# A change to a kernel

A Trainium2 kernel in raw Bass. Each change is traced through the code before it is run; then its result is given, and at the end why.

## The inputs

From the reference program:

~~~python
kernel_name = 'mk_flamingo_gated_d1_seqx_r2_0bf9e9'
~~~

The reference program's inputs, by name, type and shape:

~~~text
x: float32 [16, 256, 1024]
ctx_512: float32 [16, 256, 256]
g_xattn: float32 [1]
g_ffn: float32 [1]
L0_ffn_w_cls: float32 [64, 1024]
L0_ffn_bias: float32 [64]
L0_ffn_w_gate_up: float32 [32, 1024, 1024]
L0_ffn_w_down: float32 [32, 512, 1024]
~~~

## The kernel

This version passes the check below. Parts that the changes do not touch are left out, as marked.

~~~python
from contextlib import ExitStack
import concourse.bass as bass
from concourse import mybir
F32 = mybir.dt.float32
F16 = mybir.dt.float16
I32 = mybir.dt.int32
U32 = mybir.dt.uint32
ALU = mybir.AluOpType
ACT = mybir.ActivationFunctionType
AXX = mybir.AxisListType.X
P = 128
D = 32
G = 4
KV = 8
NH = G * KV
S = 256
T2 = S // P
H = NH * D
KB = H // P
NROUTED = 32
NALL = 64
TOPK = 8
CAP = 512
CT = CAP // P
# ... lines 25 to 29 left out
XS_SCALE = 64.0
C_SCALE = 16.0
W_SCALE = 256.0
A_SCALE = 32.0
M_SCALE = 32768.0
VW = 2 * D
# ... lines 36 to 41 left out
Y_BANK = (4, 0, 2, 4)
FREE = 2
Y_FREE = 8
class Tally:
    def __init__(self, engine, sem, base=0):
        self.engine, self.sem, self.base, self.n = engine, sem, base, 0
    def add(self, instruction):
# ... lines 49 to 51 left out
    def wait(self, value=None):
# ... lines 53 to 55 left out
def gated_block_kernel(nc, x, ctx_512, g_xattn, g_ffn, w_cls, bias, w_gate_up, w_down, out, nb=16, ne=NROUTED):
    ntok = nb * S
    x_v = x.rearrange("b (t p) h -> b p t h", p=P)
    c_v = ctx_512.rearrange("b (t p) h -> b p t h", p=P)
    o_v = out.rearrange("b (t p) h -> b p t h", p=P)
# ... lines 61 to 69 stand in the diff
        stack = [whole]
        def sb(name, shape, dt=F32):
            return stack[-1].enter_context(nc.sbuf_tensor(name, shape, dt))
        def sem(name):
# ... lines 74 to 79 stand in the diff
        stack.append(first)
        x1 = sb("x1", [P, T2, H])
        xq = sb("xq", [P, T2, H])
        qf = sb("qf", [P, 2, 2, S])
        qh = sb("qh", [P, 2, 4, S], F16)
        ql = sb("ql", [P, 2, 4, S], F16)
        cx = sb("cx", [P, T2, KV, D])
        kd = sb("kd", [P, T2, KV, 96], F16)
        qs = sb("qs", [98, 2, NH, S], F16)
        ks = sb("ks", [98, 2, KV, S], F16)
        prob = sb("prob", [P, 8, G * S])
        xr = sb("xr", [P, T2, H])
        xn = sb("xn", [P, T2, H])
        vf = sb("vf", [P, 2, T2, KV, VW])
        ot = sb("ot", [P, 2, G // 2, S])
        mx = sb("mx", [P, T2, NH])
        mpair = sb("mpair", [P, 2, T2, 2, NH // 2], F16)
# ... lines 97 to 105 stand in the diff
        rstd = sb("rstd", [P, 2, T2])
        nmr = sb("nmr", [P, 2, T2])
        half = sb("half", [P, T2])
        recip = sb("recip", [P, T2, G])
        gates = sb("gates", [P, 2])
        tgate = sb("tgate", [P, 2])
# ... lines 112 to 118 stand in the diff
        slot0 = sb("slot0", [P, NROUTED])
        token = sb("token", [P, T2, TOPK])
        lg = sb("lg", [P, T2, NALL])
        lmax = sb("lmax", [P, T2])
        lneg = sb("lneg", [P, T2])
        lexp = sb("lexp", [P, T2, NALL])
        lsum = sb("lsum", [P, T2])
        lrec = sb("lrec", [P, T2])
        score = sb("score", [P, T2, NALL])
        biased = sb("biased", [P, T2, NALL])
# ... lines 129 to 131 left out
        left = sb("left", [P, T2, NALL])
        mask = sb("mask", [P, T2, NALL], F16)
        wsel = sb("wsel", [P, T2, NALL])
# ... lines 135 to 143 left out
        pick = sb("pick", [P, 2, T2, TOPK, NROUTED])
        picked = sb("picked", [P, 2, T2 * TOPK])
# ... lines 146 to 159 stand in the diff
        sg = sb("sg", [P, 2, CAP])
        a32 = sb("a32", [P, 2, CAP])
        apair = sb("apair", [P, 2, FB, CAP], F16)
        ys = sb("ys", [P, CT, H])
        ps_s = psum[:, 0:2, :]
        ps_t = psum[:, 2:4, :]
        ps_v = psum[:, 4, :].rearrange("p (u s) -> p u s", u=G // 2)
        ps_o = psum[:, 6, :].rearrange("p (t g d) -> p t g d", t=T2, g=G)
        X_BANK = (5, 7)
# ... lines 169 to 180 stand in the diff
        slots_in = [sem("slots_in0"), sem("slots_in1")]
        gslots_in = [sem("gslots_in0"), sem("gslots_in1")]
        xg_clear = sem("xg_clear")
        gathered = sem("gathered")
        first_in = [sem(f"first_in{c}") for c in range(CT)]
# ... lines 186 to 190 left out
        setup_dve = sem("setup_dve")
        setup_act = sem("setup_act")
        wc_t = sem("wc_t")
# ... lines 194 to 202 left out
        x_free = [sem("x_free0"), sem("x_free1")]
# ... lines 204 to 206 left out
        t_full, t_free = sem("t_full"), sem("t_free")
        v_full, v_free = sem("v_full"), sem("v_free")
# ... lines 209 to 215 stand in the diff
        stage1 = sem("stage1")
        wgu_hi, wgu_lo = sem("wgu_hi"), sem("wgu_lo")
        wdn_hi, wdn_lo = sem("wdn_hi"), sem("wdn_lo")
        gt_full, gt_free = sem("gt_full"), sem("gt_free")
# ... lines 220 to 223 left out
        def on(b, lag):
            return not isinstance(b, int) or 0 <= b + lag < nb
        def at_step(b, n):
            return isinstance(b, int) and b == n
        def fills_of(step):
            lag = {"K": 1, "Q": 2, "M": 1, "X": -2, "L": -2, "C": -2}
# ... lines 230 to 246 left out
        def x_bank(name, b):
            n = nth_fill(b, name) if isinstance(b, int) else nth_fill(2, name)
            return n % 2
# ... lines 250 to 255 left out
        def step_r(b, name):
            return b + 1 if name == "X0" else b + 2
# ... lines 258 to 286 left out
        def _(sp):
            sp.dma_start(gates[:, 0:1], g_xattn.rearrange("(a b) -> a b", a=1).to_broadcast([P, 1])).then_inc(small_in, 16)
            sp.dma_start(gates[:, 1:2], g_ffn.rearrange("(a b) -> a b", a=1).to_broadcast([P, 1])).then_inc(small_in, 16)
            sp.dma_start(bias_b[:], bias.rearrange("(a b) -> a b", a=1).to_broadcast([P, NALL])).then_inc(small_in, 16)
            sp.dma_start(wcraw, w_cls).then_inc(small_in, 16)
# ... lines 292 to 313 left out
            def maxima_rows(b, par, hf):
                fs = step_p(b, f"M{hf}")
                sp.wait_ge(x_free[x_bank(f"M{hf}", fs)], before(f"M{hf}", fs) + 1)
                hs = hf * NH // 2
                for part in range(2):
                    sp.dma_start(qs[96 + part:97 + part, par, hs:hs + NH // 2, :],
                                 mrow[16 * part:16 * part + 16, hf, :]).then_inc(mrow_in[hf], 16)
            def load_r(b):
                if not is_first(b):
                    sp.wait_ge(x2_ready, b)
                sp.dma_start(xr[:], x_v[b]).then_inc(xr_in, 16)
# ... lines 325 to 333 stand in the diff
                if on(b, 0):
                    maxima_rows(b, par, 1)
# ... lines 336 to 345 left out
                if on(b, 3):
                    load_c(b + 3)
# ... lines 348 to 354 stand in the diff
                    for i in range(4):
                        weights(0, i)
                if at_step(b, nb):
                    sp.wait_ge(t_full, 32 * nb)
                    for i in range(4, CHUNKS):
                        weights(0, i)
            def weights(e, i):
# ... lines 362 to 366 left out
                if i < FB:
                    for h in range(2):
                        sp.dma_start(wraw[:, i, h * HALF:(h + 1) * HALF].rearrange("p (k f) -> p k f", k=KB),
# ... lines 370 to 374 left out
            def get_slots(e, par):
                if not (isinstance(e, int) and e < 2):
                    sp.wait_ge(added, 16 * CT * (e - 1))
# ... lines 378 to 380 left out
            loops(sp, step)
            for half_out in lists_out:
# ... lines 383 to 389 stand in the diff
                elif not (isinstance(e, int) and e < 2):
                    sp.wait_ge(gathered, 16 * CT * (e - 2))
# ... lines 392 to 395 left out
            def step2(e, par, last):
                if is_first(e):
                    first_wait(sp)
                if not last:
# ... lines 400 to 403 left out
                if not last:
# ... lines 405 to 408 left out
            sp.wait_ge(added, 16 * CT * ne)
        @block.gpsimd
        def _(pool):
# ... lines 412 to 417 left out
            pool.memset(ident[:], 0.0).then_inc(consts, 1)
# ... lines 419 to 441 left out
            def carry_wait(n):
                pool.wait_ge(pool_order, n0 + n)
                pool.tensor_tensor(spare[:, 2:3], spare[:, 3:4], spare[:, 3:4], ALU.mult).then_inc(pool_order, 1)
            def power(which, n):
                pool.wait_ge(var_ready, n)
                pool.tensor_tensor(rstd[:, which], veps[:, which], half[:], ALU.pow).then_inc(rstd_ready, 1)
# ... lines 448 to 451 left out
            def low_q(b, k):
                taken, n = q_taken(b, f"Q{k}")
                pool.wait_ge(taken, n)
                pool.tensor_tensor(ql[:, k // 2, 2 * (k % 2):2 * (k % 2) + 2], qf[:, k % 2],
                                   qh[:, k // 2, 2 * (k % 2):2 * (k % 2) + 2], ALU.subtract).then_inc(qlo_ready, 1)
# ... lines 457 to 474 left out
            def step(b, par):
                for kv in range(KV):
# ... lines 477 to 485 left out
                    if kv == 3 and at_step(b, nb):
                        scatter(b - 3, 1 - par, 10, T2 * TOPK)
                    elif kv >= 3 and on(b, -3) and not at_step(b, nb):
                        if kv > 3 and not early(b):
                            paced(b, kv, kv if on(b, -4) else kv - 3)
                        if at_step(b, nb - 1) or early(b):
# ... lines 492 to 501 left out
            for half_out in lists_out:
# ... lines 503 to 509 stand in the diff
            def gather(e, par):
                pool.wait_ge(gslots_in[par], 8 * e + 16 if par == 0 else 8 * (e + 1))
                if not is_first(e):
                    pool.wait_ge(gt_full, 8 * e)
# ... lines 514 to 520 stand in the diff
                pool.wait_ge(slots_in[par], 8 * e + 16 if par == 0 else 8 * (e + 1))
                if not is_first(e):
                    pool.wait_ge(added, 16 * CT * e)
                for i, c in enumerate(BLOCK_ORDER):
                    pool.wait_ge(y_free, 8 * e + 2 * (i + 1) + Y_FREE)
                    carry_wait((CT + 1) * e + i + 3 - (max(0, e + 3 - ne) if isinstance(e, int) else 0))
                    pool.indirect_dma_start(
                        out=o_rows, out_offset=bass.IndirectOffsetOnAxis(ap=slots[:, par, c, 0:1].bitcast(U32), axis=0),
                        in_=ys[:, c, :], in_offset=None, bounds_check=ntok - 1, oob_is_err=False,
                        compute_op=ALU.add).then_inc(added, 16)
            def step2(e, par, last):
                if not isinstance(e, int) or e + 2 < ne:
                    gather(e + 2, par)
                add(e, par, last)
# ... lines 535 to 537 left out
            pool.wait_ge(added, 16 * CT * ne)
        @block.scalar
# ... lines 540 to 546 stand in the diff
                    act.wait_ge(nmr_ready, nth_norm1(b))
                    if not is_first(b):
                        act.wait_ge(x_full, of_q(b - 1, "Q3"))
                act.activation(xq[:, t], x1[:, t], ACT.Identity, scale=rstd[:, 0, t:t + 1],
                               bias=nmr[:, 0, t:t + 1]).then_inc(xq_ready, 1)
            def hi_k(b):
# ... lines 553 to 555 left out
                for c in (0, 2):
                    act.activation(kd[:, :, :, c * D:(c + 1) * D], cx[:], ACT.Copy, scale=C_SCALE).then_inc(khi_ready, 1)
            def hi_x(b, t):
                if t == 0:
# ... lines 560 to 569 stand in the diff
                act.activation(ks[0:96, par, 4 * u:4 * u + 4, :].rearrange("p k s -> p (k s)"), ps_x16[x][0:96, :],
                               ACT.Copy).then_inc(x_free[x], 1)
            def q_stack(b, k):
# ... lines 573 to 577 left out
                x = x_bank(f"Q{k}", b - 2)
                rows = ps_x[x].rearrange("p (k s) -> p k s", k=2)
                act.activation(qh[:, k // 2, 2 * (k % 2):2 * (k % 2) + 2], rows, ACT.Copy)
                act.activation(qf[:, k % 2], rows, ACT.Copy).then_inc(x_free[x], 1)
            def m_rows(b, hf):
# ... lines 583 to 585 left out
                x = x_bank(f"M{hf}", step_p(b, f"M{hf}"))
                act.activation(mrow[:, hf, :], ps_x16[x][0:32, 0:S], ACT.Copy).then_inc(x_free[x], 1)
# ... lines 588 to 600 stand in the diff
                    act.wait_ge(v_full, 8 * b + kv - 3)
                for pr in range(2):
                    act.wait_ge(t_full, 32 * b + 4 * kv + 2 * tt + pr + 1)
                    act.activation(prob[:, u, 512 * pr:512 * pr + 512], ps_t[:, pr], ACT.Exp,
                                   scale=1.0 / (XS_SCALE * C_SCALE * float(D) ** 0.5)).then_inc(t_free, 1)
            def take_heads(b, kv):
# ... lines 607 to 610 left out
                act.activation(ot[:, kv % 2], ps_v, ACT.Copy).then_inc(v_free, 1)
            def gu_hi(e, j, h):
# ... lines 613 to 616 left out
                act.activation(wgu[:, j % 2, h, 0], wraw[:, j, h * HALF:(h + 1) * HALF], ACT.Copy,
                               scale=W_SCALE).then_inc(wgu_hi, 1)
            def dn_hi(e, n2):
                act.wait_ge(w_in[FB + n2], 32 * (e + 1))
                if not is_first(e):
                    act.wait_ge(y_full, 8 * e)
                act.activation(wdn[:, n2, 0], wraw[:, FB + n2], ACT.Copy, scale=W_SCALE).then_inc(wdn_hi, 1)
# ... lines 624 to 660 left out
            act.wait_ge(lexp_ready, 2 * nb)
            act.activation(tgate[:, 0:1], tgate[:, 1:2], ACT.Copy).then_inc(stage1, 1)
            act.wait_ge(stage1, 4)
            act.activation(tgate[:, 0:1], tgate[:, 1:2], ACT.Copy).then_inc(y_free, Y_FREE)
            def silu(e, j):
                n = FB * e + j
                act.wait_ge(gu_full, 2 * n + 1)
                act.wait_ge(a32_ready, n - 1 + FREE)
                act.activation(sg[:, j % 2], ps_gu[:, j % 2, 0], ACT.Silu, scale=1.0 / (XS_SCALE * W_SCALE)).then_inc(sg_ready, 1)
            def act_hi(e, j):
                n = FB * e + j
                act.wait_ge(a32_ready, n + 1 + FREE)
                if not is_first(e) and j == 0:
                    act.wait_ge(y_full, 8 * e)
                act.activation(apair[:, 0, j], a32[:, j % 2], ACT.Copy).then_inc(ahi_ready, 1)
            def y_out(e, par, i, n2):
                c = BLOCK_ORDER[i]
                act.wait_ge(y_full, 8 * e + 2 * i + n2 + 1)
                if not is_first(e) and i == 0 and n2 == 0:
# ... lines 680 to 685 stand in the diff
                    for h in range(2):
                        if h == 1:
# ... lines 688 to 690 left out
                        elif not last:
                            gu_hi(e + 1, j - 2, h)
                    if j < 2:
                        dn_hi(e, j)
# ... lines 695 to 701 stand in the diff
            setup = Tally(dve, dve_order)
# ... lines 703 to 718 stand in the diff
                for t in range(T2):
                    for c in range(2):
                        tally.add(dve.bn_stats(stats[:, which, t, c], src[:, t, 512 * c:512 * c + 512]))
                tally.wait()
                carry_wait(tally)
                for t in range(T2):
                    tally.add(dve.bn_aggr(mv[:, which, t], stats[:, which, t]))
                tally.wait()
                scale = XS_SCALE ** -2
                dve.tensor_scalar(veps[:, which], mv[:, which, :, 1], scale, LN_EPS * scale, ALU.mult, ALU.add).then_inc(var_ready, 1)
            def norm_shift(which, n):
                dve.wait_ge(rstd_ready, n)
                dve.scalar_tensor_tensor(out=nmr[:, which], in0=mv[:, which, :, 0], scalar=-1.0, in1=rstd[:, which],
                                         op0=ALU.mult, op1=ALU.mult).then_inc(nmr_ready, 1)
# ... lines 733 to 735 left out
            def low_k(b):
                dve.wait_ge(khi_ready, 2 * b + 2)
                dve.scalar_tensor_tensor(out=kd[:, :, :, D:2 * D].rearrange("p t k d -> p (t k) d"),
                                         in0=cx[:].rearrange("p t k d -> p (t k) d"), scalar=C_SCALE,
                                         in1=kd[:, :, :, 0:D].rearrange("p t k d -> p (t k) d"),
                                         op0=ALU.mult, op1=ALU.subtract).then_inc(kd_ready, 1)
            def maxima(b, kv, t):
                for pr in range(2):
# ... lines 744 to 748 left out
                    dve.tensor_reduce(mx[:, t, h:h + 5:4], ps_s[:, pr].rearrange("p (h s) -> p h s", h=2),
                                      AXX, ALU.max).then_inc(s_free, 1)
            def max_pairs(b, hf, tally):
# ... lines 752 to 755 left out
                link(dve.tensor_scalar(mpair[:, hf, :, 0, :], src, -1.0 / M_SCALE, None, ALU.mult), tally)
                dve.scalar_tensor_tensor(out=mpair[:, hf, :, 1, :], in0=src, scalar=-1.0 / M_SCALE,
                                         in1=mpair[:, hf, :, 0, :], op0=ALU.mult, op1=ALU.subtract).then_inc(mpair_ready, 1)
            def heads_out(b, kv, tally):
                dve.wait_ge(o_full, 8 * b + kv + 1)
                link(dve.reciprocal(recip[:], ps_o[:, :, :, D]), tally)
                dve.tensor_tensor(at[:, :, G * kv:G * kv + G, :], ps_o[:, :, :, 0:D],
                                  recip[:].unsqueeze(3).to_broadcast([P, T2, G, D]), ALU.mult).then_inc(o_free, 1)
            def residual(b, tally):
                dve.wait_ge(xr_in, 16 * (b + 1))
# ... lines 766 to 791 stand in the diff
                link(dve.reciprocal(lrec[:], lsum[:]), tally)
                link(dve.tensor_tensor(score[:], lexp[:], bc(lrec[:].unsqueeze(2), [P, T2, NALL]), ALU.mult), tally)
                link(dve.tensor_tensor(biased[:], score[:], bc(bias_b[:].unsqueeze(1), [P, T2, NALL]), ALU.add), tally)
                carry_wait(tally)
                for t in range(T2):
                    tally.add(dve.max(top[:, t], biased[:, t]))
                tally.wait()
                carry_wait(tally)
                for t in range(T2):
                    tally.add(dve.max_index(topi[:, t], top[:, t], biased[:, t]))
                    tally.add(dve.match_replace(left[:, t], top[:, t], biased[:, t], -1e30))
                tally.wait()
                dve.tensor_tensor(mask[:], left[:], biased[:], ALU.not_equal).then_inc(mask_ready, 1)
                tally.add(dve.tensor_copy(topf[:], topi[:]))
# ... lines 806 to 823 left out
            def positions(b, tally):
                x = x_bank("C", step_r(b, "C"))
                dve.wait_ge(x_full, of_r(b, "C"))
                px = ps_x[x][:, 0:3 * NROUTED].rearrange("p (t e) -> p t e", t=3)
                link(dve.tensor_tensor(pos[:], px[:, 0:2], bc(carry[:].unsqueeze(1), [P, T2, NROUTED]), ALU.add), tally)
                dve.tensor_tensor(carry[:], px[:, 2], carry[:], ALU.add).then_inc(x_free[x], 1)
# ... lines 830 to 837 left out
            def entries_b(b, par, tally):
# ... lines 839 to 845 left out
                dve.tensor_scalar(token[:], token[:], float(S), None, ALU.add).then_inc(entry_ready, 1)
# ... lines 847 to 855 left out
            def gu_lo(e, j, h):
                dve.wait_ge(wgu_hi, 2 * FB * e + 2 * j + h + 1)
                dve.scalar_tensor_tensor(out=wgu[:, j % 2, h, 1], in0=wraw[:, j, h * HALF:(h + 1) * HALF], scalar=W_SCALE,
                                         in1=wgu[:, j % 2, h, 0], op0=ALU.mult, op1=ALU.subtract).then_inc(wgu_lo, 1)
            def dn_lo(e, n2):
                dve.wait_ge(wdn_hi, 2 * e + n2 + 1)
                dve.scalar_tensor_tensor(out=wdn[:, n2, 1], in0=wraw[:, FB + n2], scalar=W_SCALE, in1=wdn[:, n2, 0],
                                         op0=ALU.mult, op1=ALU.subtract).then_inc(wdn_lo, 1)
            def step(b, par):
# ... lines 865 to 870 left out
                for kv in range(KV):
# ... lines 872 to 877 left out
                        entries_a(b - 3, tally)
                    if kv == 3 and on(b, -1):
# ... lines 880 to 887 stand in the diff
                    if kv >= 3 and on(b, 0):
                        heads_out(b, kv - 3, tally)
# ... lines 890 to 898 left out
                        max_pairs(b + 1, 0, tally)
                    if kv == 4 and on(b, 2):
# ... lines 901 to 908 stand in the diff
                        router_w(b - 2, tally)
                    if kv >= 4 and at_step(b, nb + 2):
                        gu_lo(0, (kv - 4) // 2, kv % 2)
                    if kv == 0 and at_step(b, nb + 1):
                        dve.wait_ge(v_full, 8 * nb)
                        dve.memset(xg[:], 0.0).then_inc(xg_clear, 1)
                tally.close(own(b))
            loops(dve, step, mybir.EngineType.DVE)
            dve.wait_ge(x_free[x_bank("C", nb + 1)], before("C", nb + 1) + 1)
            dve.tensor_copy(filled[:], carry[0:1, :]).then_inc(filled_set, 1)
            dve.memset(spare[:, 4:5], 0.0).then_inc(stage1, 1)
            dve.memset(spare[:, 0:1], 0.0).then_inc(a32_ready, FREE)
# ... lines 921 to 930 stand in the diff
                dve.wait_ge(sg_ready, n + 1)
                if not (isinstance(n, int) and n < 2):
                    dve.wait_ge(alo_ready, n - 1)
                dve.scalar_tensor_tensor(out=a32[:, j % 2], in0=ps_gu[:, j % 2, 1],
                                         scalar=A_SCALE / (XS_SCALE * W_SCALE), in1=sg[:, j % 2],
                                         op0=ALU.mult, op1=ALU.mult).then_inc(a32_ready, 1)
            def act_lo(e, j):
                n = FB * e + j
                dve.wait_ge(ahi_ready, n + 1)
                dve.tensor_tensor(apair[:, 1, j], a32[:, j % 2], apair[:, 0, j], ALU.subtract).then_inc(alo_ready, 1)
            def step2(e, par, last):
                for j in range(FB):
                    gate_up(e, j)
                    for h in range(2):
# ... lines 945 to 948 left out
                        elif not last:
# ... lines 950 to 952 left out
                if not last:
# ... lines 954 to 957 left out
            loops2(dve, step2)
# ... lines 959 to 973 stand in the diff
                    pe.wait_ge(x_free[x_bank(name, b)], n)
                return ps_x16[x_bank(name, b)]
            def k_transpose(b, u):
                pe.wait_ge(kd_ready, b + 1)
                px = take_bank(f"K{u}", b - 1)
                for k in range(4):
                    for t in range(T2):
                        mm = pe.transpose(px[0:96, k * S + t * P:k * S + (t + 1) * P], kd[:, t, 4 * u + k, 0:96], ident[:])
                mm.then_inc(x_full, 1)
            def q_transpose(b, k):
                if k == 0:
                    pe.wait_ge(xq_ready, 2 * (b + 1))
                take_bank(f"Q{k}", b - 2)
                px = ps_x[x_bank(f"Q{k}", b - 2)]
                for i in range(2):
                    for t in range(T2):
                        mm = pe.transpose(px[:, (2 * i + t) * P:(2 * i + t + 1) * P],
                                          xq[:, t, (2 * k + i) * P:(2 * k + i + 1) * P], identf[:])
                mm.then_inc(x_full, 1)
            def m_transpose(b, hf):
                pe.wait_ge(mpair_ready, 2 * b + hf + 1)
                px = take_bank(f"M{hf}", step_p(b, f"M{hf}"))
                for t in range(T2):
                    mm = pe.transpose(px[0:32, t * P:(t + 1) * P], mpair[:, hf, t].rearrange("p a h -> p (a h)"), ident[:])
                mm.then_inc(x_full, 1)
            def scores(b, par, kv, t):
                if kv % 4 == 0 and t == 0:
                    u = kv // 4
                    pe.wait_ge(q_in[u], 192 * (b + 1))
                    pe.wait_ge(x_free[x_bank(f"K{u}", b - 1)], before(f"K{u}", b - 1) + 1)
                for pr in range(2):
# ... lines 1005 to 1007 left out
                    for i in range(2):
                        h = head(kv, 2 * pr + i)
                        mm = pe.matmul(ps_s[:, pr, i * S:(i + 1) * S], qs[0:96, par, h, t * P:(t + 1) * P],
                                       ks[0:96, par, kv, :], start=True, stop=True)
                    mm.then_inc(s_full, 1)
# ... lines 1013 to 1022 left out
            def values(b, par, kv, u):
# ... lines 1024 to 1030 left out
                for tt in range(2):
                    for i in range(2):
                        g = 2 * u + i
                        mm = pe.matmul(ps_v[VW * i:VW * (i + 1), u, :], vf[:, par, tt, kv, :],
                                       prob[:, (2 * kv + tt) % 8, g * S:(g + 1) * S], start=(tt == 0), stop=(tt == 1))
                if u == 1:
                    mm.then_inc(v_full, 1)
            def o_transpose(b, kv):
# ... lines 1039 to 1042 left out
                for t in range(T2):
                    for u in range(G // 2):
                        mm = pe.transpose(ps_o[:, t, 2 * u:2 * u + 2, :].rearrange("p g d -> p (g d)"),
                                          ot[:, kv % 2, u, t * P:(t + 1) * P], identf[:])
# ... lines 1047 to 1056 stand in the diff
                    pe.wait_ge(x_free[x_bank(name, b + 2)], before(name, b + 2) + 1)
# ... lines 1058 to 1068 stand in the diff
                take_bank("C", b + 2)
                px = ps_x[x_bank("C", b + 2)]
                m0, m1 = mask[:, 0, 0:NROUTED], mask[:, 1, 0:NROUTED]
                n = NROUTED
                pe.matmul(px[:, 0:n], tri[:], m0, start=True, stop=True)
                pe.matmul(px[:, n:2 * n], ones[:], m0, start=True, stop=False)
                pe.matmul(px[:, n:2 * n], tri[:], m1, start=False, stop=True)
                pe.matmul(px[:, 2 * n:3 * n], ones[:], m0, start=True, stop=False)
                pe.matmul(px[:, 2 * n:3 * n], ones[:], m1, start=False, stop=True).then_inc(x_full, 1)
# ... lines 1078 to 1118 left out
                        x_transpose(b - 1, 0)
            loops(pe, step, mybir.EngineType.PE)
# ... lines 1121 to 1134 stand in the diff
                pe.wait_ge(gt_free, 8 * e + 2 * nt + FREE)
                pe.wait_ge(a32_ready, n - 1 + FREE)
                pe.wait_ge(y_free, 8 * e - 4 + 2 * s + Y_FREE)
                for h in range(2):
                    pe.wait_ge(wgu_lo, 2 * n + h + 1)
                    w = wgu[:, s, h].rearrange("p a (k f) -> p a k f", k=KB)
                    for k in range(KB):
                        for a, c in TERMS:
                            mm = pe.matmul(ps_gu[:, s, h, 0:nt * P], w[:, a, k, :], xgt[:, c, k, 0:nt * P],
                                           start=(k == 0 and (a, c) == (0, 0)), stop=(k == KB - 1 and a == 1))
                    mm.then_inc(gu_full, 1)
            def down_part(c, n2, k):
                i = BLOCK_ORDER.index(c)
                w = wdn[:, n2].rearrange("p a (k h) -> p a k h", k=FB)
                for a, o in ((0, 0), (1, 0), (0, 1)):
                    mm = pe.matmul(psum[:, Y_BANK[i] + n2, :], apair[:, o, k, c * P:(c + 1) * P], w[:, a, k, :],
                                   start=(k == 0 and (a, o) == (0, 0)), stop=(k == FB - 1 and o == 1))
                return mm
            def down(e, c, skipped):
# ... lines 1154 to 1156 left out
                if i > 0:
                    pe.wait_ge(a32_ready, FB * e + FB - 2 + i + FREE)
                for ks in (range(FB - 1), range(FB - 1, FB)):
                    for n2 in range(2):
                        if FB - 1 in ks:
                            pe.wait_ge(alo_ready, FB * e + FB)
                        elif i == 0:
                            pe.wait_ge(y_free, 8 * e + n2 - 1 + Y_FREE)
                        for k in ks:
                            mm = down_part(c, n2, k)
                        if FB - 1 in ks:
                            mm.then_inc(y_full, 1 + 2 * skipped * n2)
            def products(e, nt):
# ... lines 1170 to 1174 left out
                if nt == 1:
                    pe.wait_ge(y_free, 8 * e + Y_FREE)
                    pe.matmul(psum[:, Y_BANK[0] + 1, 0:1], ident[:], ident[:, 0:1], start=True, stop=True).then_inc(y_full, 2 * (CT - 1))
            def closing(e, last):
# ... lines 1179 to 1183 left out
                for k in range(FB):
                    pe.wait_ge(alo_ready, FB * e + k + 1)
                    mm = down_part(0, 0, k)
                    if not last and k < 2:
                        t_rows(e + 1, 2 + k)
                mm.then_inc(y_full, 1)
            def opening(e, nt):
                if e is None or not is_first(e):
                    pe.wait_ge(y_free, 8 * ((ne if e is None else e) - 1) + 2 + Y_FREE)
                    for k in range(FB):
                        mm = down_part(0, 1, k)
                        if k == 0 and e is not None and nt <= 2:
                            mm.then_inc(gt_full, 4)
                        if k + 4 < 2 * nt:
                            t_rows(e, k + 4, CT - nt if k + 5 == 2 * nt else 0)
                    mm.then_inc(y_full, 1)
# ... lines 1200 to 1244 left out
~~~

## The check

Each version is built for the chip and then run in the instruction-level simulator with its race detector on. The run must end, and the outputs must be finite and agree with the reference within bounds. A version can fail by a data race, a semaphore race, a deadlock, NaN or inf, wrong values, a read of memory that it has not written, or a refusal by the build. The simulator fills memory that was never written with NaN and refuses most reads of bytes that still belong to an earlier tile.

## Change 1, to the kernel above

~~~diff
--- before.py
+++ after.py
@@ -61,9 +61,9 @@
     o_rows = out.rearrange("b s h -> (b s) h")
     gu_v = w_gate_up.rearrange("e (k p) (h f) -> e p k h f", p=P, h=2)
     dn_v = w_down.rearrange("e (k p) h -> e p k h", p=P)
-    pairs = nc.dram_tensor("pairs", [ntok, 2 * H], F16).ap()
+    rows = nc.dram_tensor("rows", [ntok, H], F32).ap()
     lists = nc.dram_tensor("lists", [NROUTED * CAP, 2], I32).ap()
-    pairs_v = pairs.rearrange("(b t p) h -> b p t h", p=P, t=T2)
+    rows_v = rows.rearrange("(b t p) h -> b p t h", p=P, t=T2)
     lists_v = lists.rearrange("(e c p) w -> e p c w", p=P, c=CT)
     lists_all = lists.rearrange("(p a) w -> p (a w)", p=P)
     with ExitStack() as whole:
@@ -74,6 +74,7 @@
             return whole.enter_context(nc.semaphore(name))
         psum = whole.enter_context(nc.psum_tensor("psum", [P, 8, 512], F32))
         ident = sb("ident", [P, P], F16)
+        identf = sb("identf", [P, P])
         spare = sb("spare", [P, 5])
         filled = sb("filled", [1, NROUTED], I32)
         first = ExitStack()
@@ -97,9 +98,8 @@
         mrow = sb("mrow", [32, 2, S], F16)
         at = sb("at", [P, T2, NH, D])
         x2 = sb("x2", [P, T2, H])
-        xs = sb("xs", [P, T2, 2, H], F16)
-        xt = sb("xt", [P, 2, T2, KB, P], F16)
-        wc = sb("wc", [P, KB, 2, NALL], F16)
+        xt = sb("xt", [P, T2, KB, P])
+        wc = sb("wc", [P, KB, NALL])
         stats = sb("stats", [P, 2, T2, 2, 6])
         mv = sb("mv", [P, 2, T2, 2])
         veps = sb("veps", [P, 2, T2])
@@ -112,7 +112,6 @@
         tg_at = sb("tg_at", [P, 1])
         tg_ff = sb("tg_ff", [P, 1])
         bias_b = sb("bias_b", [P, NALL])
-        identf = sb("identf", [P, P])
         tri = sb("tri", [P, P], F16)
         ones = sb("ones", [P, P], F16)
         iota_e = sb("iota_e", [P, NROUTED])
@@ -146,14 +145,13 @@
         dest = sb("dest", [P, 2, T2 * TOPK], I32)
         entry = sb("entry", [P, 2, T2 * TOPK, 2], I32)
         wcraw = at[0:NALL, 0].rearrange("p h d -> p (h d)")
-        wcpair = prob[0:NALL, 0, :].bitcast(F16).rearrange("p (u h) -> p u h", u=2)
         empty = sb("empty", [P, NROUTED * CT, 2], I32)
         stack.pop()
         first.close()
         wraw = sb("wraw", [P, CHUNKS, 2048])
         wgu = sb("wgu", [P, 2, 2, 2, HALF], F16)
         wdn = sb("wdn", [P, 2, 2, 2048], F16)
-        xg = sb("xg", [P, CT, 2, H], F16)
+        xg = sb("xg", [P, CT, H])
         xgt = sb("xgt", [P, 2, KB, CAP], F16)
         gslots = sb("gslots", [P, 2, CT, 2], I32)
         slots = sb("slots", [P, 2, CT, 2], I32)
@@ -169,12 +167,12 @@
         ps_x = [psum[:, k, :] for k in X_BANK]
         ps_x16 = [psum[:, k, :].bitcast(F16) for k in X_BANK]
         ps_gu = psum[:, 0:4, :].rearrange("p (r h) n -> p r h n", r=2)
-        ps_g16 = [psum[:, 6, :].bitcast(F16), psum[:, 7, :].bitcast(F16)]
+        ps_g = [psum[:, 6, :], psum[:, 7, :]]
         small_in = sem("small_in")
         x1_in, cx_in, xr_in = sem("x1_in"), sem("cx_in"), sem("xr_in")
         v_in = sem("v_in")
         mrow_in = [sem("mrow_in0"), sem("mrow_in1")]
-        x2_out, pairs_out = sem("x2_out"), sem("pairs_out")
+        x2_out, rows_out = sem("x2_out"), sem("rows_out")
         lists_set = sem("lists_set")
         lists_out = [sem("lists_out0"), sem("lists_out1")]
         w_in = [sem(f"w_in{i}") for i in range(CHUNKS)]
@@ -209,7 +207,7 @@
         o_full, o_free = sem("o_full"), sem("o_free")
         x2_ready = sem("x2_ready")
         xhi_ready = sem("xhi_ready")
-        xs_ready = sem("xs_ready")
+        gh_ready = sem("gh_ready")
         lneg_ready, lexp_ready = sem("lneg_ready"), sem("lexp_ready")
         mask_ready = sem("mask_ready")
         entry_ready = sem("entry_ready")
@@ -325,9 +323,9 @@
             def store_x2(b):
                 sp.wait_ge(x2_ready, b + 1)
                 sp.dma_start(o_v[b], x2[:]).then_inc(x2_out, 16)
-            def store_pairs(b):
-                sp.wait_ge(xs_ready, 2 * b + 2)
-                sp.dma_start(pairs_v[b], xs[:].rearrange("p t a h -> p t (a h)")).then_inc(pairs_out, 16)
+            def store_rows(b):
+                sp.wait_ge(xhi_ready, 2 * b + 2)
+                sp.dma_start(rows_v[b], xn[:]).then_inc(rows_out, 16)
             def step(b, par):
                 if on(b, 1):
                     q_rows(b + 1, 1 - par, 1)
@@ -348,7 +346,7 @@
                 if on(b, 1):
                     maxima_rows(b + 1, 1 - par, 0)
                 if on(b, -1):
-                    store_pairs(b - 1)
+                    store_rows(b - 1)
                 if at_step(b, nb - 1):
                     sp.wait_ge(q_in[1], 192 * nb)
                     sp.wait_ge(x_full, of_p(nb - 1, "K1"))
@@ -383,7 +381,7 @@
                 sp.wait_ge(half_out, 8 * T2 * TOPK * nb)
             sp.wait_ge(stage1, 4)
             sp.wait_ge(x2_out, 16 * nb)
-            sp.wait_ge(pairs_out, 16 * nb)
+            sp.wait_ge(rows_out, 16 * nb)
             def get_gslots(e, par):
                 if isinstance(e, int) and e == 2:
                     first_wait(sp)
@@ -503,7 +501,7 @@
                 pool.wait_ge(half_out, 8 * T2 * TOPK * nb)
             pool.memset(slots[:], 0).then_inc(stage1, 1)
             pool.wait_ge(stage1, 4)
-            pool.wait_ge(pairs_out, 16 * nb)
+            pool.wait_ge(rows_out, 16 * nb)
             pool.wait_ge(x2_out, 16 * nb)
             pool.wait_ge(xg_clear, 1)
             n0 += carries(nb + 3)
@@ -514,7 +512,7 @@
                 carry_wait(e if isinstance(e, int) and e < 2 else (CT + 1) * (e - 2) + 2)
                 for c in range(CT):
                     pool.indirect_dma_start(
-                        out=xg[:, c].rearrange("p a h -> p (a h)"), out_offset=None, in_=pairs,
+                        out=xg[:, c], out_offset=None, in_=rows,
                         in_offset=bass.IndirectOffsetOnAxis(ap=gslots[:, par, c, 0:1].bitcast(U32), axis=0),
                         bounds_check=ntok - 1, oob_is_err=False).then_inc(first_in[c] if is_first(e) else gathered, 16)
             def add(e, par, last):
@@ -540,7 +538,6 @@
         def _(act):
             act.wait_ge(small_in, 64)
             act.activation(tgate[:], gates[:], ACT.Tanh).then_inc(setup_act, 1)
-            act.activation(wcpair[:, 0, :], wcraw, ACT.Copy, scale=W_SCALE).then_inc(setup_act, 1)
             act.wait_ge(consts, 2)
             def norm_q(b, t):
                 if t == 0:
@@ -560,10 +557,9 @@
                     act.wait_ge(nmr_ready, nth_norm2(b))
                     if not is_first(b):
                         act.wait_ge(x_full, of_r(b - 1, "X3"))
-                        act.wait_ge(pairs_out, 16 * b)
-                for to in (xs[:, t, 0, :], xn[:, t]):
-                    act.activation(to, x2[:, t], ACT.Identity, scale=rstd[:, 1, t:t + 1],
-                                   bias=nmr[:, 1, t:t + 1]).then_inc(xhi_ready, 1)
+                        act.wait_ge(rows_out, 16 * b)
+                act.activation(xn[:, t], x2[:, t], ACT.Identity, scale=rstd[:, 1, t:t + 1],
+                               bias=nmr[:, 1, t:t + 1]).then_inc(xhi_ready, 1)
             def k_stack(b, par, u):
                 act.wait_ge(x_full, of_p(b, f"K{u}"))
                 x = x_bank(f"K{u}", b - 1)
@@ -588,13 +584,13 @@
             def x_stack(b, u):
                 act.wait_ge(x_full, of_r(b, f"X{u}"))
                 x = x_bank(f"X{u}", step_r(b, f"X{u}"))
-                act.activation(xt[:, u % 2, u // 2].rearrange("p k s -> p (k s)"), ps_x16[x],
+                act.activation(xt[:, u // 2, 4 * (u % 2):4 * (u % 2) + 4].rearrange("p k s -> p (k s)"), ps_x[x],
                                ACT.Copy).then_inc(x_free[x], 1)
             def router_exp(b):
                 act.wait_ge(lneg_ready, b + 1)
                 for t in range(T2):
                     act.activation(lexp[:, t], lg[:, t], ACT.Exp, bias=lneg[:, t:t + 1],
-                                   scale=1.0 / (XS_SCALE * W_SCALE)).then_inc(lexp_ready, 1)
+                                   scale=1.0 / XS_SCALE).then_inc(lexp_ready, 1)
             def exps(b, kv, tt):
                 u = (2 * kv + tt) % 8
                 if tt == 0 and not (is_first(b) and kv < 4):
@@ -680,6 +676,12 @@
                     act.wait_ge(added, 16 * CT * e)
                 act.activation(ys[:, c, n2 * 512:(n2 + 1) * 512], psum[:, Y_BANK[i] + n2, :], ACT.Copy,
                                scale=slots[:, par, c, 1:2].bitcast(F32)).then_inc(y_free, 1)
+            def take_hi(e, u):
+                c, k = u // 2, 4 * (u % 2)
+                act.wait_ge(gt_full, 8 * e + u + 1)
+                act.wait_ge(gt_free, 8 * e + u - 1 + FREE)
+                act.activation(xgt[:, 0, k:k + 4, c * P:(c + 1) * P], ps_g[u % 2].rearrange("p (k t) -> p k t", k=4),
+                               ACT.Copy).then_inc(gh_ready, 1)
             def step2(e, par, last):
                 for j in range(FB):
                     silu(e, j)
@@ -695,7 +697,12 @@
                 act.wait_ge(slots_in[par], 8 * e + 16 if par == 0 else 8 * (e + 1))
                 for i in range(CT):
                     for n2 in range(2):
+                        if i == CT - 1 and not last:
+                            for u in range(4 * n2, 4 * n2 + 4):
+                                take_hi(e + 1, u)
                         y_out(e, par, i, n2)
+            for u in range(8):
+                take_hi(0, u)
             loops2(act, step2)
         @block.vector
         def _(dve):
@@ -703,16 +710,13 @@
             def link(ins, tally):
                 tally.add(ins)
                 tally.wait()
-            dve.wait_ge(setup_act, 2)
+            dve.wait_ge(setup_act, 1)
             dve.tensor_copy(tg_at[:], tgate[:, 0:1]).then_inc(setup_dve, 1)
             dve.tensor_scalar(tg_ff[:], tgate[:, 1:2], ROUTE_SCALE / (A_SCALE * W_SCALE), None, ALU.mult).then_inc(setup_dve, 1)
-            dve.scalar_tensor_tensor(out=wcpair[:, 1, :], in0=wcraw, scalar=W_SCALE, in1=wcpair[:, 0, :],
-                                     op0=ALU.mult, op1=ALU.subtract).then_inc(setup_dve, 1)
-            for u in range(2):
-                dve.wait_ge(wc_t, u + 1)
-                dve.tensor_copy(wc[:, :, u, :], ps_x16[0][:, 0:KB * NALL].rearrange("p (k e) -> p k e", k=KB)).then_inc(setup_dve, 1)
+            dve.wait_ge(wc_t, 1)
+            dve.tensor_copy(wc[:].rearrange("p k e -> p (k e)"), ps_x[0][:, 0:KB * NALL]).then_inc(setup_dve, 1)
             dve.wait_ge(consts, 2)
-            dve.wait_ge(setup_dve, 5)
+            dve.wait_ge(setup_dve, 3)
             def carry_wait(tally):
                 tally.add(dve.memset(spare[:, 0:1], 0.0))
             def norm_stats(src, which, tally):
@@ -766,26 +770,22 @@
                 dve.wait_ge(o_free, 8 * (b + 1))
                 if not is_first(b):
                     dve.wait_ge(x2_out, 16 * b)
-                    dve.wait_ge(xs_ready, 2 * b)
+                    dve.wait_ge(xhi_ready, 2 * b)
                 dve.scalar_tensor_tensor(out=x2[:].rearrange("p t h -> p (t h)"), in0=at[:].rearrange("p t h d -> p (t h d)"),
                                          scalar=tg_at[:], in1=xr[:].rearrange("p t h -> p (t h)"),
                                          op0=ALU.mult, op1=ALU.add).then_inc(x2_ready, 1)
             def stats_x(b, tally):
                 dve.wait_ge(x2_ready, b + 1)
                 norm_stats(x2, 1, tally)
-            def low_x(b, t):
-                dve.wait_ge(xhi_ready, 4 * b + 2 * t + 2)
-                dve.tensor_tensor(xs[:, t, 1], xn[:, t], xs[:, t, 0], ALU.subtract).then_inc(xs_ready, 1)
             def bc(ap, shape):
                 return ap.to_broadcast(shape)
             def router_a(b, tally):
                 x = x_bank("L", step_r(b, "L"))
                 dve.wait_ge(x_full, of_r(b, "L"))
-                dve.tensor_reduce(lg[:], ps_x[x][:, 0:2 * T2 * NALL].rearrange("p (t a e) -> p t e a", t=T2, a=2),
-                                  AXX, ALU.add).then_inc(x_free[x], 1)
+                dve.tensor_copy(lg[:].rearrange("p t e -> p (t e)"), ps_x[x][:, 0:T2 * NALL]).then_inc(x_free[x], 1)
                 dve.wait_ge(x_free[x], before("L", step_r(b, "L")) + 1)
                 link(dve.tensor_reduce(lmax[:], lg[:], AXX, ALU.max), tally)
-                dve.tensor_scalar(lneg[:], lmax[:], -1.0 / (XS_SCALE * W_SCALE), None, ALU.mult).then_inc(lneg_ready, 1)
+                dve.tensor_scalar(lneg[:], lmax[:], -1.0 / XS_SCALE, None, ALU.mult).then_inc(lneg_ready, 1)
             def router_b(b, tally):
                 dve.wait_ge(lexp_ready, 2 * b + 2)
                 link(dve.tensor_reduce(lsum[:], lexp[:], AXX, ALU.add), tally)
@@ -880,8 +880,6 @@
                         stats_x(b - 1, tally)
                     if kv == 4 and on(b, -1):
                         norm_shift(1, nth_norm2(b - 1))
-                    if kv == 6 and on(b, -1):
-                        low_x(b - 1, 0)
                     scored(kv, 1)
                     if kv < 3 and on(b, -1):
                         heads_out(b - 1, kv + KV - 3, tally)
@@ -901,8 +899,6 @@
                         low_k(b + 2)
                     if kv == 5 and on(b, -2):
                         router_b(b - 2, tally)
-                    if kv == 6 and on(b, -1):
-                        low_x(b - 1, 1)
                     if kv == 6 and on(b, -2):
                         positions(b - 2, tally)
                     if kv == 7 and on(b, -2):
@@ -921,10 +917,10 @@
             dve.memset(spare[:, 1:2], 0.0).then_inc(gt_free, FREE)
             dve.wait_ge(stage1, 4)
             def take_t(e, u):
-                c, part = u // 2, u % 2
-                dve.wait_ge(gt_full, 8 * e + u + 1)
-                dve.tensor_copy(xgt[:, part, :, c * P:(c + 1) * P],
-                                ps_g16[u % 2].rearrange("p (k t) -> p k t", k=KB)).then_inc(gt_free, 1)
+                c, k = u // 2, 4 * (u % 2)
+                dve.wait_ge(gh_ready, 8 * e + u + 1)
+                dve.tensor_tensor(xgt[:, 1, k:k + 4, c * P:(c + 1) * P], ps_g[u % 2].rearrange("p (k t) -> p k t", k=4),
+                                  xgt[:, 0, k:k + 4, c * P:(c + 1) * P], ALU.subtract).then_inc(gt_free, 1)
             def gate_up(e, j):
                 n = FB * e + j
                 dve.wait_ge(gu_full, 2 * n + 2)
@@ -959,15 +955,11 @@
         @block.tensor
         def _(pe):
             pe.wait_ge(consts, 2)
-            pe.wait_ge(setup_act, 2)
+            pe.wait_ge(small_in, 64)
+            for k in range(KB):
+                mm = pe.transpose(ps_x[0][:, k * NALL:(k + 1) * NALL], wcraw[:, k * P:(k + 1) * P], identf[0:NALL, 0:NALL])
+            mm.then_inc(wc_t, 1)
             pe.wait_ge(setup_dve, 3)
-            for u in range(2):
-                if u:
-                    pe.wait_ge(setup_dve, 4)
-                for k in range(KB):
-                    mm = pe.transpose(ps_x16[0][:, k * NALL:(k + 1) * NALL], wcpair[:, u, k * P:(k + 1) * P], ident[0:NALL, 0:NALL])
-                mm.then_inc(wc_t, 1)
-            pe.wait_ge(setup_dve, 5)
             def take_bank(name, b):
                 n = before(name, b)
                 if not (isinstance(n, int) and n == 0):
@@ -1047,10 +1039,12 @@
                 mm.then_inc(o_full, 1)
             def x_transpose(b, u):
                 if u in (0, 2):
-                    pe.wait_ge(xs_ready, 2 * b + u // 2 + 1)
-                px = take_bank(f"X{u}", step_r(b, f"X{u}"))
-                for k in range(KB):
-                    mm = pe.transpose(px[:, k * P:(k + 1) * P], xs[:, u // 2, u % 2, k * P:(k + 1) * P], ident[:])
+                    pe.wait_ge(xhi_ready, 2 * b + u // 2 + 1)
+                take_bank(f"X{u}", step_r(b, f"X{u}"))
+                px = ps_x[x_bank(f"X{u}", step_r(b, f"X{u}"))]
+                for k in range(4):
+                    at_k = 4 * (u % 2) + k
+                    mm = pe.transpose(px[:, k * P:(k + 1) * P], xn[:, u // 2, at_k * P:(at_k + 1) * P], identf[:])
                 mm.then_inc(x_full, 1)
             def logits(b):
                 for name in ("X2", "X3"):
@@ -1058,11 +1052,9 @@
                 take_bank("L", b + 2)
                 px = ps_x[x_bank("L", b + 2)]
                 for t in range(T2):
-                    for part in range(2):
-                        for k in range(KB):
-                            mm = pe.matmul(px[:, t * 2 * NALL:(t + 1) * 2 * NALL], xt[:, part, t, k, :],
-                                           wc[:, k].rearrange("p a e -> p (a e)"), start=(part == 0 and k == 0),
-                                           stop=(part == 1 and k == KB - 1))
+                    for k in range(KB):
+                        mm = pe.matmul(px[:, t * NALL:(t + 1) * NALL], xt[:, t, k, :], wc[:, k],
+                                       start=(k == 0), stop=(k == KB - 1))
                 mm.then_inc(x_full, 1)
             def counts(b):
                 pe.wait_ge(mask_ready, b + 1)
@@ -1121,14 +1113,15 @@
             pe.wait_ge(x_free[x_bank("C", nb + 1)], before("C", nb + 1) + 1)
             pe.transpose(ps_x16[1][0:32, 0:P], ident[:, 0:32], ident[:]).then_inc(stage1, 1)
             def t_rows(e, u, skipped=0):
-                c, part = u // 2, u % 2
+                c = u // 2
                 if is_first(e):
                     pe.wait_ge(first_in[c], 16)
                 elif u == 0:
                     pe.wait_ge(gathered, 16 * CT * e)
                 pe.wait_ge(gt_free, 8 * e + u - 1 + FREE)
-                for k in range(KB):
-                    mm = pe.transpose(ps_g16[u % 2][:, k * P:(k + 1) * P], xg[:, c, part, k * P:(k + 1) * P], ident[:])
+                for k in range(4):
+                    at_k = 4 * (u % 2) + k
+                    mm = pe.transpose(ps_g[u % 2][:, k * P:(k + 1) * P], xg[:, c, at_k * P:(at_k + 1) * P], identf[:])
                 mm.then_inc(gt_full, 1 + 2 * skipped)
             TERMS = ((0, 0), (0, 1), (1, 0))
             def up(e, n, s, nt):
~~~

### Trace

1. Hunks in order.
- `pairs` (F16, 2H) becomes `rows` (F32, H).
- `identf` moves ahead of `first`.
- `xs` and `wcpair` go. `xt` is F32 [P,2,8,128], `wc` F32 [P,8,64], `xg` F32 [P,4,1024].
- `ps_g` views banks 6 and 7 as F32.
- `pairs_out` becomes `rows_out`; `xs_ready` goes, `gh_ready` comes.
- SP `store_rows` reads `xn`; final waits renamed on SP and Pool.
- The gather reads `rows`.
- ACT drops the `wcpair` copy; `hi_x` writes only `xn`; `x_stack` copies four k-blocks; Exp scale changes.
- ACT gains `take_hi`, before `loops2` and at `i == CT - 1`.
- DVE setup counts become 1, 1, 3; `residual` waits `xhi_ready`; `low_x` goes; `router_a` copies; `take_t` subtracts.
- PE transposes `wcraw`, `xn` and `xg` in F32; `logits` is one F32 group per t.

2. Setup. ACT increments `setup_act` once and DVE waits 1. DVE increments `setup_dve` three times (`tg_at`, `tg_ff`, `wc`); PE and DVE wait 3. PE reads `wcraw` after `small_in` 64, four DMAs of 16. Eight transposes [64,128] to [128,64] fill 512 fp32 columns, one bank. Can `heads_out` overwrite `at`, the alias under `wcraw`, early? DVE passes `dve.wait_ge(wc_t, 1)` first, and PE's first refill of bank 5 follows `setup_dve` 3. The lines that write `identf` are left out; `pe.wait_ge(consts, 2)` still stands first.

3. Aliasing. `identf` is needed by `t_rows` after `first.close()`, and it now sits in `whole`. Both stages start 512 B later together. `xg` stays 4·1024·4 = 16 KiB. `xs` was allocated after `xn`, so the tensors from `x1` to `ot` keep their offsets against `wraw` to `xgt`. The first stage shrinks by 8 KiB; the second grows by 512 B. `dve.memset(xg[:], 0.0)` covers rows that the bounds check skips.

4. `xhi_ready` now rises once per t: 1, 2 for b=0; 15, 16 for b=7; 31, 32 for b=15.
- `x_transpose` waits `2*b + u//2 + 1`: 1 and 2 at b=0, 31 and 32 at b=15, the matching t.
- `store_rows` waits `2*b + 2`, both halves.
- `residual` waits `2*b`, so `hi_x(b-1)` has finished reading `x2`.
- Rewriting `xn`: `hi_x` waits `x_full` of `X3` for b-1 and `rows_out` 16·b, covering the PE and DMA readers. That wait also keeps a single store in flight on `rows_out`.

5. Removed `low_x`. Its wait on `xhi_ready` put DVE behind ACT's reads of `rstd[:, 1]` and `nmr[:, 1]`. Is the next write of those now free? `stats_x(b)` waits `x2_ready` b+1, raised by `residual(b)` after `xhi_ready` 2b. `var_ready`, then Pool's `power`, then `norm_shift` all descend from it. `low_x` took no `tally`, so those counts are unmoved.

6. Router values. X-fill u transposes blocks 4(u%2) to 4(u%2)+3 of `xn[:, u//2]`, 512 columns. `x_stack` puts them in `xt[:, u//2, 4(u%2):+4]`, a contiguous run of 512. `logits` sums k=0..7 into columns 0:64, then 64:128, with `start=(k == 0)`. The Trainium skill, PSUM — Partial Sum Buffer, states that a first matmul clears the bank's written-bits and not its data. Group t=0 is complete before t=1 starts, so its sum survives. `xn` carries `XS_SCALE` and `wc` is unscaled, which matches `1.0 / XS_SCALE` in Exp and in `lneg`. Both operands are F32 in SBUF with an fp32 PSUM output. The position of `logits(b-1)` against X0 of b is in lines left out; the fill names and waits are unchanged.

7. `take_hi` and `take_t` banks, `gt_free` starting at FREE=2. For e=0:
- u=0: PE waits 1, writes bank 6, `gt_full` 1. ACT waits `gt_full` 1 and `gt_free` 1, raises `gh_ready` 1. DVE waits `gh_ready` 1, raises `gt_free` to 3.
- u=1: bank 7, wait 2, met at once.
- u=2: PE waits 3, so `take_t(0,0)`, and through it `take_hi(0,0)`, has left bank 6.
For e=15, u=0 the wait is 121, meaning 119 `take_t` done, up to (14,6), the last reader of bank 6. For e=31, u=7 the wait is 256 and `gh_ready` ends at 256.

8. Skipped blocks. For e > 0 with nt ≤ 2 `gt_full` jumps by 4; `1 + 2 * skipped` covers nt=3. Could ACT read bank 6 for u=6 while DVE reads it for u=4? The Trainium skill, PSUM — Partial Sum Buffer, counts two engines reading one bank and quadrant as a collision. `act.wait_ge(gt_free, 8 * e + u - 1 + FREE)` demands `take_t(e, u-2)` complete, which separates them. The skipped copies read finite F32 left by earlier transposes and land in columns at or above nt·128, outside `xgt[:, c, k, 0:nt * P]`.

9. `xgt` values and order. ACT writes the F16 high part; DVE writes PSUM minus high into part 1, with one PSUM input and an SBUF output. `up` waits `gt_free` 8e+2nt+2, so `take_t` up to u=2nt-1 is done, each after its `take_hi`. ACT's overwrite against DVE's read of the previous expert's high part is covered by the `gt_free` wait. The first `take_hi` comes after `act.wait_ge(stage1, 4)`. Where `t_rows(e+1, 0)` and `(e+1, 1)` stand relative to `up(e)` is left out.

10. Deadlock? ACT order for expert e: `y_out` i=0..2, `take_hi(e+1, 0..3)`, `y_out(3,0)`, `take_hi(e+1, 4..7)`, `y_out(3,1)`.
- `closing(e)` issues `t_rows(e+1, 2)`, waiting for `take_t(e+1,0)`. That needs `take_hi(e+1,0)`, which needs only `y_full` 8e+6 and `gt_full` 8e+9. Then `y_full` reaches 8e+7, which `y_out(3,0)` waits for after four `take_hi`.
- `opening(e+1)` waits `y_free` 8e+10, reached at i=0. `t_rows(e+1,6)` needs `take_hi(e+1,4)`, placed after `y_out(3,0)`, whose count came from `closing`. `y_full` 8e+8 follows.
- Pool: `gather(e+2)` waits `gt_full` 8e+16, produced in `opening(e+1)`. `add(e)` follows, and ACT needs `added` only at `y_out(e+1,0,0)`.
- With `last`, ACT and `closing` both skip.
The DVE calls of `take_t` are in lines left out; the printed `if not last:` stands after the j loop. No cycle forms on the printed lines.

11. Gather. Rows are 4096 B as before, F32 to F32, issued after `pool.wait_ge(rows_out, 16 * nb)`, when all 16 batches are written. `gather(e)` overwrites `xg` after `gt_full` 8e, when the transposes of expert e-1 are complete.

12. Weighing. Counts, banks, shapes and scales agree in every printed path. The riskiest new access is ACT's read of banks 6 and 7 beside DVE's, above all on skipped blocks; `act.wait_ge(gt_free, 8 * e + u - 1 + FREE)` and `dve.wait_ge(gh_ready, 8 * e + u + 1)` close it. Remaining doubt lies in the unprinted call order of stage two. The version is expected to pass.

Verdict before the run: it passes the check (chance of passing: 80 in 100).

### Result

The version passed the check. It also gave the right result on a Trainium2 chip.

## Why change 1 passed

A near version failed with a data race:

~~~text
PsumBankConflict: PSUM bank conflict (core 0): Activation READ(psum) and the earlier DVE READ(psum) both use PSUM bank 6, partitions 0-31, and nothing orders them: the earlier instruction is DVE instruction #1861 and engine Activation is only synchronized with DVE instructions through #1860.
Prior Instruction I-6567 : DVE TensorTensor wait:S[gh_ready]>=R[DVE_tmp_6564] out=[dt.float16@xgt_set+4352:[[8192, 128], [512, 4], [1, 128]]] in=[dt.float32@psum_set+3072:[[4096, 128], [1, 512]], dt.float16@xgt_set+256:[[8192, 128], [512, 4], [1, 128]]] op=AluOpType.subtract  update:S[gt_free]++1
[cut]
~~~

From that version to this one:

~~~diff
--- before.py
+++ after.py
@@ -680,4 +680,5 @@
                 c, k = u // 2, 4 * (u % 2)
                 act.wait_ge(gt_full, 8 * e + u + 1)
+                act.wait_ge(gt_free, 8 * e + u - 1 + FREE)
                 act.activation(xgt[:, 0, k:k + 4, c * P:(c + 1) * P], ps_g[u % 2].rearrange("p (k t) -> p k t", k=4),
                                ACT.Copy).then_inc(gh_ready, 1)
~~~

The change gives banks 6 and 7 a second reader. Before it, only DVE's `take_t` read `ps_g16`, so one queue ordered the reads. The deciding rule is in the Trainium skill, PSUM — Partial Sum Buffer: two engines on one bank and quadrant collide, reads included. The message agrees.

For a transposed block, `t_rows` waits on `gt_free`, so `gt_full` implies DVE has left the bank. For skipped blocks, `mm.then_inc(gt_full, 4)` and `1 + 2 * skipped` raise `gt_full` without that wait. `act.wait_ge(gt_free, 8 * e + u - 1 + FREE)` in `take_hi` closes the gap. At u=6 it asks for 8e+7, which is 8e+5 finished `take_t` calls, through u=4.

The near version lacks that line. Its prior instruction I-6567 waits on `gh_ready` and updates `gt_free`, so it is `take_t`. `psum_set+3072` is 6·512, bank 6. `xgt_set+256` is c=2, k=0, so u=4, and 4352 is 4096+256, part 1. The message does not name the ACT read; it is likely `take_hi(e, 6)`, released by the jump. With nt=3, `t_rows(e, 5)` waits only through `take_t(e, 3)`, so the colliding read would carry used data. The near version on a chip: not run.

The trace in hindsight. Step 8 decided it: it named the pair, DVE at u=4 and ACT at u=6 on bank 6, and the `gt_free` wait that separates them.

Step 10 leaves one wait unnamed in "needs only `y_full` 8e+6 and `gt_full` 8e+9". `take_hi(e+1, 0)` also waits for `gt_free` 8e+9, which means `take_t(e, 6)` has finished. `t_rows(e+1, 0)` waits for the same count before it raises `gt_full` 8e+9, so the `gt_full` wait already implies it and the step's conclusion stands.

Steps 2, 6, 9 and 10 rested on left-out lines: the writer of `identf`, the place of `logits`, `t_rows(e+1, 0)` against `up(e)`, and the `take_t` calls. The pass settles these for the inputs run.

To carry over. When a change adds a second engine reading a PSUM bank, check every path that raises the "full" semaphore without the producer's wait on the "free" semaphore, such as skipped blocks. On those paths the new reader must be ordered after the other reader, here by its own wait on it.
